# A change to a kernel

A Trainium2 kernel in raw Bass. Each change is traced through the code before it is run; then its result is given, and at the end why.

## The inputs

From the reference program:

~~~python
kernel_name = 'mk_cond_resid_d2_seqx_r2_135c8f'
~~~

The reference program's inputs, by name, type and shape:

~~~text
x: float32 [64, 128, 2048]
itok_B_0_15: int32 [64]
itok_B_78_3631: int32 [64]
L0_cond_weights: float32 [16, 128, 128]
L1_cond_log_dt: float32 [128]
L1_cond_C: float32 [128, 64, 2]
L1_cond_log_A_real: float32 [128, 64]
L1_cond_A_imag: float32 [128, 64]
L1_cond_D: float32 [128]
~~~

## The kernel

This version passes the check below. Parts that the changes do not touch are left out, as marked.

~~~python
import math
from contextlib import ExitStack
import concourse.bass as bass
from concourse import mybir
F32 = mybir.dt.float32
F16 = mybir.dt.float16
I32 = mybir.dt.int32
U8 = mybir.dt.uint8
ALU = mybir.AluOpType
ACT = mybir.ActivationFunctionType
P = 128
NB, H, T = 64, 128, 2048
NC = 16
# ... lines 14 to 22 stand in the diff
KS = 256.0
ROUND = 1.5 * 2.0 ** 23
TWO_PI_HI = 6.28125
TWO_PI_LO = 2 * math.pi - TWO_PI_HI
LN2_HI = 0.693359375
# ... lines 28 to 35 stand in the diff
LOOPS = (PAIRS - 4 - PEELED + 1) // UN
def ap(t, offset, dims, parts=P, first=0):
    width = 1
    for n in t.shape[1:]:
        width *= n
    return bass.AP(t, offset + first * width, [[width, parts]] + [list(d) for d in dims])
def build(nc, x, cond, length, w_in, log_dt, c_in, log_a, a_im, d_in, out):
    u_dram = nc.dram_tensor("u_scratch", [H, ROWS, NG, Q], F32, kind="Internal")
    k_dram = nc.dram_tensor("k_scratch", [H, 2, KROW], F16, kind="Internal")
    ctx = ExitStack()
    with ctx:
        def sb(name, shape, dt, where=ctx):
            return where.enter_context(nc.sbuf_tensor(name, shape, dt))
# ... lines 49 to 56 stand in the diff
        d_col = sb("d_col", [P, 1], F32)
        ident = sb("ident", [P, P], F32)
        sign = sb("sign", [P, P], F16)
        eyes = sb("eyes", [P, 2, NM], F16)
        lam_v = sb("lam_v", [P, H, 2, 2], F16)
        mask_i = sb("mask_i", [P, Q], I32)
# ... lines 63 to 73 stand in the diff
        u_t = [sb(f"u_t{i}", [P, 2, 2, 2, NG * ROWS], F16, rows) for i in range(3)]
# ... lines 75 to 81 stand in the diff
        turns = waves[:, NS:2 * NS, :]
        wide = [sb(f"wide{i}", [P, NS, H], F32, making) for i in range(4)]
        turns_r = sb("turns_r", [P, NS, H], F32, making)
        ex = [sb(f"ex{i}", [P, 2, H], F32, making) for i in range(3)]
        ex_i = sb("ex_i", [P, 2, H], I32, making)
        nat = [sb(f"nat{i}", [P, 2 * P], F32, making) for i in range(3)]
        logs = sb("logs", [P, 2, H], F32, making)
        exps = sb("exps", [P, 2, H], F32, making)
# ... lines 90 to 99 stand in the diff
        tables.close()
        sb("making_bytes", [P, (2 * NS + 1 + 5 * NS + 2 * NS) * H + 4 * 2 * H + 3 * 2 * P + 4 * H], F32)
        k_lhs = sb("k_lhs", [P, H, 16], F32)
# ... lines 103 to 105 left out
        ai, cr, ci, dec, e_re, omega, cycles, freq = (
            sb(n, [P, H], F32) for n in ("ai", "cr", "ci", "dec", "e_re", "omega", "cycles", "freq"))
        s_re, s_im, k_a, k_b, c_top = (sb(n, [P, H], F32) for n in ("s_re", "s_im", "k_a", "k_b", "c_top"))
        k_zero = sb("k_zero", [P, 1], F32)
        k_head = sb("k_head", [P, 2, P], F16)
        k_body = [sb(f"k_body{k}", [16, 2, HT, 16], F16) for k in range(2)]
        bank = ctx.enter_context(nc.psum_tensor("bank", [P, 8, 512], F32))
        s_in = [sem(f"s_in{i}") for i in range(5)]
        s_const, s_tr, s_dve, s_pool = (sem(n) for n in ("s_const", "s_tr", "s_dve", "s_pool"))
# ... lines 115 to 124 stand in the diff
        s_ut, s_uh, s_ul = (sem(n) for n in ("s_ut", "s_uh", "s_ul"))
        s_gx, s_gs, s_gh, s_g, s_lam, s_gt, s_gte = (
            sem(n) for n in ("s_gx", "s_gs", "s_gh", "s_g", "s_lam", "s_gt", "s_gte"))
        s_st, s_sth, s_stl = (sem(n) for n in ("s_st", "s_sth", "s_stl"))
        s_out, s_y, s_ov = (sem(n) for n in ("s_out", "s_y", "s_ov"))
        block = ctx.enter_context(nc.Block())
        class Chain:
            def __init__(self, eng, s):
                self.eng, self.s, self.n = eng, s, 0
            def __call__(self, ins):
# ... lines 135 to 149 stand in the diff
        def wait(eng, s, value):
# ... lines 151 to 159 stand in the diff
            sp.dma_start(nat[0][:, NM:P], log_a[:, :]).then_inc(s_in[0], 16)
            sp.dma_start(nat[1][:, 0:NM], a_im[:, :]).then_inc(s_in[0], 16)
            sp.dma_start(nat[1][:, NM:P], a_im[:, :]).then_inc(s_in[0], 16)
            sp.dma_start(nat[2][:, 0:P], c_in.rearrange("h n c -> h (n c)")).then_inc(s_in[0], 16)
            sp.dma_start(nat[2][:, P:2 * P], c_in.rearrange("h n c -> h (n c)")).then_inc(s_in[0], 16)
# ... lines 165 to 204 stand in the diff
                sp.dma_start(u_row[c % 6][:, :, :, :].rearrange("p h g q -> p h (g q)"),
                             u_dram.ap()[bass.ds(2 * (UN * i + c), 2), :, :, :].rearrange("h p g q -> p h (g q)"))\
                    .then_inc(s_row[c % 6], 16)
            def load_toeplitz(i, c):
                wait(sp, s_out, 4 * (UN * i + c - 2))
                src = bass.AP(k_dram, (UN * i + c) * (4 * KROW), [[1, P], [KROW, 4], [1, Q]])
# ... lines 211 to 226 stand in the diff
                    load_toeplitz(0, c)
            def slot(i, c):
                if has(i, c + 2):
                    load_toeplitz(i, c + 2)
                if has(i, c + 3):
                    load_u(i, c + 3)
                if has(i, c - 1):
# ... lines 234 to 240 stand in the diff
            do(pool.memset(ident[:, :], 0.0))
            do(pool.affine_select(out=ident[:, :], in_=ident[:, :], compare_op=ALU.not_equal, fill=1.0,
                                  base=0, pattern=[[-1, P]], channel_multiplier=1))
            for n in range(NS):
                do(pool.memset(p2[:, n:n + 1], 2.0 ** n))
            do(pool.memset(quarter_turn[:, :], math.pi / 2))
            do(pool.memset(sign[:, :], 0.0))
            do(pool.memset(eyes[:, :, :], 0.0))
            for lo, fill in ((0, 1.0), (NM, -1.0)):
                part = sign[lo:lo + NM, lo:lo + NM]
                do(pool.affine_select(out=part, in_=part, compare_op=ALU.not_equal, fill=fill,
                                      base=0, pattern=[[-1, NM]], channel_multiplier=1))
                for half in range(2):
                    part = eyes[lo:lo + NM, half, :]
# ... lines 255 to 261 stand in the diff
                wait(pool, s_g, n - 1)
                for dst, ta, tb in ((g_x, a_re, b_re), (g_y, a_imt, b_imt)):
                    for h in range(2):
                        o = (2 * n + h) * 16
                        pool.tensor_tensor(out=ap(dst[r], h * Q, [[16, 16], [1, 16]]),
                                           in0=ap(ta, o, [[1, 16], [0, 16]]),
                                           in1=ap(tb, o, [[0, 16], [1, 16]]), op=MUL).then_inc(s_gx, 1)
                pool.wait_ge(s_gx, 4 * n + 4)
                pool.tensor_tensor(out=g_x[r][:, :, :], in0=g_x[r][:, :, :], in1=g_y[r][:, :, :], op=SUB)\
# ... lines 271 to 278 stand in the diff
                pool.tensor_tensor(out=lam_sb[c % 2][:, :, :, :, :].rearrange("p h a k m -> p (h a) k m"),
                                   in0=ap(eyes, 0, [[0, 4], [NM, 2], [1, NM]]),
                                   in1=ap(lam_v, 8 * n, [[2, 4], [1, 2], [0, NM]]), op=MUL).then_inc(s_lam, 1)
# ... lines 282 to 297 stand in the diff
            pe.wait_ge(s_const, 2)
            pe.wait_ge(s_in[0], 96)
            srcs = [nat[0][:, 0:P], nat[1][:, 0:P],
                    ap(nat[2], 0, [[P, 2], [2, NM]]), ap(nat[2], 1, [[P, 2], [2, NM]])]
# ... lines 302 to 329 stand in the diff
                pe.wait_ge(s_g, n + 1)
                wait(pe, s_gte, 2 * n)
                for h in range(2):
# ... lines 333 to 339 stand in the diff
                q, g, n = k // NG, k % NG, UN * i + c
                if k == 0:
                    pe.wait_ge(s_row[c % 6], 16 * (i + c // 6 + 1))
                if g == 0:
                    wait(pe, s_ul, 4 * n + q - 1)
                h, tb = q // 2, q % 2
                last = pe.transpose(bank[:, 4 + q % 2, g * P:(g + 1) * P],
                                    u_row[c % 6][:, h, g, tb * P:(tb + 1) * P], ident[:, :])
                if g == NG - 1:
                    last.then_inc(s_ut, 1)
            SPLIT = ((0, 0), (1, 0), (0, 1))
            def inputs_to_state(i, c):
                n = UN * i + c
                pe.wait_ge(s_gte, 2 * n + 2)
                pe.wait_ge(s_ul, 4 * n + 4)
                wait(pe, s_stl, 7 * n)
# ... lines 356 to 363 stand in the diff
                n = UN * i + c
                pe.wait_ge(s_lam, n + 1)
                pe.wait_ge(s_sth, 7 * n + j)
                pe.wait_ge(s_stl, 7 * n + j)
                for h in range(2):
# ... lines 369 to 385 stand in the diff
                        lhs = u[:, h, tb, a, gr * ROWS:(gr + 1) * ROWS]
                        for b in range(2 - a):
# ... lines 388 to 400 stand in the diff
            transpose_g(0, 0)
            for k in range(16):
                transpose_u(0, 0, k)
# ... lines 404 to 428 stand in the diff
            act.dma_start(w_f[:, :, :], w_in.rearrange("s c d -> c s d")).then_inc(s_in[2], 16)
            def waves_of_turns():
# ... lines 431 to 433 left out
                act.wait_ge(s_abs, 1)
                act.activation(turns, turns, ACT.Abs).then_inc(s_abs, 1)
# ... lines 436 to 460 stand in the diff
                n = UN * i + c
                act.wait_ge(s_ut, 4 * n + q + 1)
                if q == 0:
                    wait(act, s_out, 4 * (n - 2))
                act.activation(u_t[c % 3][:, q // 2, q % 2, 0, :], bank[:, 4 + q % 2, :], ACT.Copy, scale=US)\
                    .then_inc(s_uh, 1)
            def g_hi(i, c):
# ... lines 468 to 474 stand in the diff
                    act.wait_ge(s_gt, 2 * n + h + 1)
                    wait(act, s_st, 7 * (n - 1) - 6)
                    act.activation(gt_sb[c % 2][:, h, :, :, :].rearrange("p a b m -> p (a b m)"),
                                   bank[:, 6 + h, :], ACT.Copy).then_inc(s_gte, 1)
            def state_hi(i, c, j):
                n = UN * i + c
                act.wait_ge(s_st, 7 * n + j)
                if j == 1:
                    wait(act, s_out, 4 * (n - 1))
                act.activation(state(st_sb[c % 2], 0, j), new_state(j), ACT.Copy).then_inc(s_sth, 1)
            def out_evac(i, c, v):
                n = UN * i + c
# ... lines 487 to 514 stand in the diff
            do = Chain(dve, s_dve)
            def ts(o, a, s1, s2, op0, op1=None):
                do(dve.tensor_scalar(o, a, s1, s2, op0, op1) if op1 else dve.tensor_scalar(o, a, s1, None, op0))
            def tt(o, a, b, op):
                do(dve.tensor_tensor(out=o, in0=a, in1=b, op=op))
            def stt(o, a, s, b, op0, op1):
                do(dve.scalar_tensor_tensor(out=o, in0=a, scalar=s, in1=b, op0=op0, op1=op1))
            def exponential(o, v, k, r, p, ki):
                ts(r, v, 88.0, -87.0, ALU.min, ALU.max)
                ts(k, r, 1 / math.log(2.0), ROUND, MUL, ADD)
                ts(k, k, ROUND, None, SUB)
                stt(r, k, -LN2_HI, r, MUL, ADD)
                stt(r, k, -LN2_LO, r, MUL, ADD)
                ts(p, r, 1 / 5040, None, MUL)
                for d in (720, 120, 24, 6, 2, 1):
                    stt(p, p, 1 / d, r, ADD, MUL)
                ts(ki, k, 127.0, 2.0 ** 23, ADD, MUL)
                stt(o, p, 1.0, ki.bitcast(F32), ADD, MUL)
            def rsqrt(y, d, t):
                ts(y.bitcast(I32), d.bitcast(I32), -0.5, float(0x5F3759DF), MUL, ADD)
                for _ in range(3):
                    tt(t, y, y, MUL)
# ... lines 537 to 550 stand in the diff
            do(dve.tensor_copy(e_re[:, :], exps[:, 1, :]))
            tt(om, ai[:, :], dt, MUL)
            stt(dec[:, :], exps[:, 1, :], -1.0, dt, MUL, MUL)
            ts(cy, om, 1 / (2 * math.pi), ROUND, MUL, ADD)
            ts(cy, cy, ROUND, None, SUB)
            stt(om, cy, -TWO_PI_HI, om, MUL, ADD)
            stt(om, cy, -TWO_PI_LO, om, MUL, ADD)
            ts(f, om, 1 / (2 * math.pi), None, MUL)
            dve.wait_ge(s_const, 12)
            tt(turns, ap(freq, 0, [[0, NS], [1, H]]), ap(p2, 0, [[1, NS], [0, H]]), MUL)
            ts(turns_r[:, :, :], turns, ROUND, ROUND, ADD, SUB)
            do(dve.tensor_tensor(out=turns, in0=turns, in1=turns_r[:, :, :], op=SUB))
            dve.sem_inc(s_turn, 1)
            r, k, p, ki = (w[:, :, :] for w in wide)
            amp = pw_re[:, :, :]
            tt(r, ap(dec, 0, [[0, NS], [1, H]]), ap(p2, 0, [[1, NS], [0, H]]), MUL)
# ... lines 567 to 639 left out
            for lo, sg in ((0, 1.0), (NM, -1.0)):
                part = slice(lo, lo + NM)
# ... lines 642 to 647 left out
            def product(dst, p1, f1, p2_, f2, op, z0, z, hn):
                for h0 in range(0, H, hn):
# ... lines 650 to 654 left out
                    tt(v(dst, z0), v(p1, 0), fac(*f1), MUL)
                    tt(tmp, v(p2_, 0), fac(*f2), MUL)
                    tt(v(dst, z0), v(dst, z0), tmp, op)
            for re, im, s0 in ((b_re, b_imt, 0), (a_re, a_imt, 4)):
                for lv in range(4):
                    z, fr, fi = 1 << lv, (pw_re, (s0 + lv) * H), (pw_im, (s0 + lv) * H)
                    hn = min(H, 256 // z)
                    product(re, re, fr, im, fi, SUB, z, z, hn)
                    product(im, re, fi, im, fr, ADD, z, z, hn)
            product(k_lhs, a_re, (k_a, 0), a_imt, (k_b, 0), ADD, 0, 16, 16)
            for lo, re_at, im_at, sg in ((0, 0, 1, 1.0), (NM, 1, 0, -1.0)):
                part = slice(lo, lo + NM)
                for at, t, s in ((re_at, pw_re, 1.0), (im_at, pw_im, sg)):
                    hi = ap(lam_v, at, [[4, H]], NM, lo)
# ... lines 669 to 694 stand in the diff
                dve.scalar_tensor_tensor(out=t[:, q // 2, q % 2, 1, :], in0=bank[:, 4 + q % 2, :], scalar=US,
                                         in1=t[:, q // 2, q % 2, 0, :], op0=MUL, op1=SUB).then_inc(s_ul, 1)
            def state_lo(i, c, j):
                dve.wait_ge(s_sth, 7 * (UN * i + c) + j)
                dve.tensor_tensor(out=state(st_sb[c % 2], 1, j), in0=new_state(j),
                                  in1=state(st_sb[c % 2], 0, j), op=SUB).then_inc(s_stl, 1)
            def overlay(i, c, v):
                dve.wait_ge(s_y, 4 * (UN * i + c) + v + 1)
                at = 4 * (c % 2) + v
                dve.memset(pad[0:1, at:at + 1], 0.0)
                g2 = slice(2 * (v % 2), 2 * (v % 2) + 2)
                dve.copy_predicated(o_sb[2 * (c % 2) + v // 2][:, g2, :].rearrange("p g (b t) -> p (g b) t", t=P),
# ... lines 707 to 724 stand in the diff
def kernel(**inputs):
    import numpy as _np
# ... lines 727 to 740 left out
~~~

## The check

Each version is built for the chip and then run in the instruction-level simulator with its race detector on. The run must end, and the outputs must be finite and agree with the reference within bounds. A version can fail by a data race, a semaphore race, a deadlock, NaN or inf, wrong values, a read of memory that it has not written, or a refusal by the build. The simulator fills memory that was never written with NaN and refuses most reads of bytes that still belong to an earlier tile.

## Change 1, to the kernel above

~~~diff
--- before.py
+++ after.py
@@ -14,9 +14,9 @@
 NM = 64
 Q = 256
 NJ = T // Q
-BG = 16
-NG = NB // BG
-ROWS = NJ * BG
+JJ = 2
+NG = NJ // JJ
+ROWS = JJ * NB
 HT = H // 2
 NS = 9
 US = 8.0
@@ -28,8 +28,11 @@
 LN2_LO = math.log(2.0) - LN2_HI
 KROW = 3 * P
 MUL, ADD, SUB = ALU.mult, ALU.add, ALU.subtract
-TAPS = 44
+TAPS = 30
+PIECES = 5
 WAVES = 4
+XS = 6
+STAGES = 4
 PAIRS = H // 2
 UN = 6
 PEELED = 3
@@ -49,8 +52,8 @@
         def sem(name):
             return ctx.enter_context(nc.semaphore(name))
         cond_sb = sb("cond_sb", [1, NB], I32)
-        len_i = sb("len_i", [P, NG], I32)
-        len_f = sb("len_f", [P, NG], F32)
+        len_i = sb("len_i", [P, 1], I32)
+        len_f = sb("len_f", [P, NG + 1], F32)
         row_i = sb("row_i", [P, 1], I32)
         row_f = sb("row_f", [P, 1], F32)
         pad = sb("pad", [P, 8], F32)
@@ -63,11 +66,11 @@
         mask = sb("mask", [P, NG, Q], U8)
         a_re, a_imt = (sb(f"alpha_{n}", [P, H, 16], F32) for n in ("re", "im"))
         b_re, b_imt = (sb(f"beta_{n}", [P, H, 16], F32) for n in ("re", "im"))
-        w_f = sb("w_f", [P, NC, H], F32)
         mixing = ExitStack()
-        x_f = [sb(f"x_f{i}", [P, T], F32, mixing) for i in range(4)]
-        stage = [sb(f"stage{i}", [P, NJ, 2, Q], F32, mixing) for i in range(3)]
-        w_buf = [sb(f"w_buf{i}", [P, H], F32, mixing) for i in range(4)]
+        w_f = sb("w_f", [P, NC, H], F32, mixing)
+        x_f = [sb(f"x_f{i}", [P, T], F32, mixing) for i in range(XS)]
+        stage = [sb(f"stage{i}", [P, JJ, NG, Q], F32, mixing) for i in range(STAGES)]
+        w_buf = [sb(f"w_buf{i}", [P, H], F32, mixing) for i in range(XS)]
         mixing.close()
         rows = ExitStack()
         u_row = [sb(f"u_row{i}", [P, 2, NG, Q], F32, rows) for i in range(6)]
@@ -75,7 +78,7 @@
         o_sb = [sb(f"o_sb{i}", [P, NG, Q], F32, rows) for i in range(4)]
         rows.close()
         top = ExitStack()
-        sb("mixing_bytes", [P, max(4 * T + 3 * NJ * 2 * Q + 4 * H,
+        sb("mixing_bytes", [P, max((XS + STAGES) * T + (XS + NC) * H,
                                    6 * 2 * NG * Q + 3 * 4 * NG * ROWS + 4 * NG * Q)], F32)
         making = ExitStack()
         waves = sb("waves", [P, 2 * NS + 1, H], F32, making)
@@ -90,10 +93,10 @@
         pw_re, pw_im = (sb(f"pw_{n}", [P, NS, H], F32, making) for n in ("re", "im"))
         making.close()
         tables = ExitStack()
-        st_sb = [sb(f"st_sb{i}", [P, 2, 2, NG, NJ, BG], F16, tables) for i in range(2)]
+        st_sb = [sb(f"st_sb{i}", [P, 2, 2, NG * ROWS], F16, tables) for i in range(2)]
         g_x = [sb(f"g_x{i}", [P, 2, Q], F32, tables) for i in range(2)]
         g_y = [sb(f"g_y{i}", [P, 2, Q], F32, tables) for i in range(2)]
-        g_sb = [sb(f"g_sb{i}", [P, 2, 2, Q], F16, tables) for i in range(3)]
+        g_sb = [sb(f"g_sb{i}", [P, 2, 2, Q], F16, tables) for i in range(6)]
         gt_sb = [sb(f"gt_sb{i}", [P, 2, 2, 2, P], F16, tables) for i in range(2)]
         lam_sb = [sb(f"lam_sb{i}", [P, 2, 2, 2, NM], F16, tables) for i in range(2)]
         toep = [sb(f"toep{i}", [P, 2, 2, Q], F16, tables) for i in range(3)]
@@ -115,10 +118,10 @@
         s_turn, s_wave, s_abs, s_wi = (sem(n) for n in ("s_turn", "s_wave", "s_abs", "s_wi"))
         s_tab, s_msk, s_zero = (sem(n) for n in ("s_tab", "s_msk", "s_zero"))
         s_km, s_kh, s_kl, s_kd = (sem(n) for n in ("s_km", "s_kh", "s_kl", "s_kd"))
-        s_x = [sem(f"s_x{i}") for i in range(4)]
-        s_w = [sem(f"s_w{i}") for i in range(4)]
+        s_x = [sem(f"s_x{i}") for i in range(XS)]
+        s_w = [sem(f"s_w{i}") for i in range(XS)]
         s_mm, s_ev = sem("s_mm"), sem("s_ev")
-        s_us = [sem(f"s_us{i}") for i in range(3)]
+        s_us = [sem(f"s_us{i}") for i in range(STAGES)]
         s_row = [sem(f"s_row{i}") for i in range(6)]
         s_store = [sem(f"s_store{i}") for i in range(4)]
         s_t = [sem(f"s_t{i}") for i in range(3)]
@@ -135,15 +138,13 @@
                 ins.then_inc(self.s, 1)
                 self.n += 1
                 self.eng.wait_ge(self.s, self.n)
-        def batch(n):
-            return (n % NG) * BG + n // NG
         def slots(eng, body):
             for c in range(PEELED):
                 body(0, c)
             with eng.Fori(0, LOOPS) as i:
                 for c in range(PEELED, PEELED + UN):
                     body(i, c)
-            for c in range(UN * LOOPS + PEELED, PAIRS + 1):
+            for c in range(UN * LOOPS + PEELED, PAIRS + 2):
                 body(0, c)
         def has(i, c):
             return not isinstance(i, int) or 0 <= c < PAIRS
@@ -151,9 +152,9 @@
             if not isinstance(value, int) or value > 0:
                 eng.wait_ge(s, value)
         def state(t, part, j):
-            return ap(t, part * NG * ROWS + j * BG, [[2 * NG * ROWS, 2], [ROWS, NG], [1, BG]])
+            return ap(t, part * NG * ROWS + j * NB, [[2 * NG * ROWS, 2], [1, NB]])
         def new_state(j):
-            return bank[:, 0:2, (j - 1) * NB:j * NB].rearrange("p h (g b) -> p h g b", b=BG)
+            return bank[:, 0:2, (j - 1) * NB:j * NB]
         @block.sync
         def _(sp):
             sp.dma_start(nat[0][:, 0:NM], log_a[:, :]).then_inc(s_in[0], 16)
@@ -165,40 +166,32 @@
             sp.dma_start(cond_sb[:, :], cond.rearrange("(a b) -> a b", a=1)).then_inc(s_in[3], 16)
             sp.dma_start(logs[:, 0, :], log_dt.partition_broadcast(P)).then_inc(s_in[1], 16)
             def load_x(n):
-                wait(sp, s_mm, n - 3)
-                sp.dma_start(x_f[n % 4][:, :], x[batch(n), :, :]).then_inc(s_x[n % 4], 16)
+                wait(sp, s_mm, n - XS + 1)
+                sp.dma_start(x_f[n % XS][:, :], x[n, :, :]).then_inc(s_x[n % XS], 16)
             def load_w(n):
-                sel = sp.value_load(cond_sb[0:1, batch(n):batch(n) + 1], min_val=0, max_val=NC - 1)
-                wait(sp, s_mm, n - 3)
-                sp.dma_start(w_buf[n % 4][:, :], ap(w_f, sel * H, [[1, H]])).then_inc(s_w[n % 4], 16)
-            def store_u(m):
-                sp.wait_ge(s_ev, 4 * (m + 1))
-                dst = bass.AP(u_dram, (m // 2 * NG + m % 2 * 2) * Q,
-                              [[ROWS * NG * Q, H], [BG * NG * Q, NJ], [1, 2 * Q]])
-                sp.dma_start(dst, stage[m % 3][:, :, :, :].rearrange("p j g t -> p j (g t)")).then_inc(s_us[m % 3], 16)
-            for n in range(4):
+                sel = sp.value_load(cond_sb[0:1, n:n + 1], min_val=0, max_val=NC - 1)
+                wait(sp, s_mm, n - XS + 1)
+                sp.dma_start(w_buf[n % XS][:, :], ap(w_f, sel * H, [[1, H]])).then_inc(s_w[n % XS], 16)
+            def store_u(n):
+                sp.wait_ge(s_ev, 2 * (n + 1))
+                dst = bass.AP(u_dram, n * NG * Q, [[ROWS * NG * Q, H], [NB * NG * Q, JJ], [1, NG * Q]])
+                sp.dma_start(dst, stage[n % STAGES][:, :, :, :].rearrange("p j a t -> p j (a t)"))\
+                    .then_inc(s_us[n % STAGES], 16)
+            for n in range(XS):
                 load_x(n)
-            for j in range(NJ):
-                sp.dma_start(len_i[j * BG:(j + 1) * BG, :], length.rearrange("(g b) -> b g", b=BG),
+            sp.wait_ge(s_in[3], 16)
+            sp.wait_ge(s_wi, 1)
+            for n in range(XS):
+                load_w(n)
+            for j in range(JJ):
+                sp.dma_start(len_i[j * NB:(j + 1) * NB, :], length.rearrange("(b a) -> b a", a=1),
                              allow_slow_non_contiguous=True).then_inc(s_in[4], 16)
             sp.dma_start(d_col[:, :], d_in.rearrange("(h a) -> h a", a=1)).then_inc(s_in[4], 16)
-            sp.wait_ge(s_in[3], 16)
-            sp.wait_ge(s_wi, 1)
-            for n in range(4):
-                load_w(n)
             for n in range(NB):
-                if n + 4 < NB:
-                    load_x(n + 4)
-                    load_w(n + 4)
-                if n % 2:
-                    store_u(n // 2)
-                if n == TAPS + 4:
-                    for k in range(2):
-                        sp.wait_ge(s_kl, k + 1)
-                        for part in range(2):
-                            dst = bass.AP(k_dram, (2 * HT * k + part) * KROW + P, [[16, 16], [2 * KROW, HT], [1, 16]])
-                            sp.dma_start(dst, k_body[k][:, part, :, :]).then_inc(s_kd, 16)
-                    sp.dma_start(k_dram.ap()[:, :, 0:P], k_head[:, :, :]).then_inc(s_kd, 16)
+                if 1 <= n <= NB - XS:
+                    load_x(n + XS - 1)
+                    load_w(n + XS - 1)
+                store_u(n)
             def load_u(i, c):
                 if c >= 6 or not isinstance(i, int):
                     sp.wait_ge(s_ov, 4 * (UN * i + c - 5))
@@ -211,16 +204,16 @@
                 sp.dma_start(toep[c % 3][:, :, :, :].rearrange("p h a t -> p (h a) t"), src)\
                     .then_inc(s_t[c % 3], 16)
             def store_out(i, c):
-                for v in range(4):
-                    wait(sp, s_ov, 4 * (UN * i + c) + v + 1)
-                    for g in (2 * (v % 2), 2 * (v % 2) + 1):
-                        dst = bass.AP(out.tensor, (2 * (UN * i + c) + v // 2) * T + g * (BG * H * T),
-                                      [[Q, NJ], [H * T, BG], [1, Q]])
-                        sp.dma_start(dst, o_sb[2 * (c % 2) + v // 2][:, g, :])\
-                            .then_inc(s_store[2 * (c % 2) + v // 2], 16)
+                for h in range(2):
+                    o = 2 * (c % 2) + h
+                    sp.wait_ge(s_ov, 4 * (UN * i + c) + 2 * h + 2)
+                    for j in range(JJ):
+                        dst = bass.AP(out.tensor, (2 * (UN * i + c) + h) * T + j * Q,
+                                      [[H * T, NB], [JJ * Q, NG], [1, Q]])
+                        sp.dma_start(dst, o_sb[o][j * NB:(j + 1) * NB, :, :]).then_inc(s_store[o], 16)
             sp.wait_ge(s_kd, 80)
-            for r in range(3):
-                sp.wait_ge(s_us[r], 16 * len(range(r, NB // 2, 3)))
+            for r in range(STAGES):
+                sp.wait_ge(s_us[r], 16 * len(range(r, NB, STAGES)))
             for c in range(3):
                 load_u(0, c)
                 if c < 2:
@@ -234,7 +227,7 @@
                     store_out(i, c - 1)
             slots(sp, slot)
             for o in range(4):
-                sp.wait_ge(s_store[o], 64 * (PAIRS // 2))
+                sp.wait_ge(s_store[o], 32 * (PAIRS // 2))
         @block.gpsimd
         def _(pool):
             do = Chain(pool, s_const)
@@ -255,7 +248,7 @@
                     do(pool.affine_select(out=part, in_=part, compare_op=ALU.not_equal, fill=1.0,
                                           base=0, pattern=[[-1, NM]], channel_multiplier=1))
             do(pool.iota(mask_i[:, :], pattern=[[1, Q]], base=0, channel_multiplier=0))
-            do(pool.iota(row_i[:, :], pattern=[[0, 1]], base=0, channel_multiplier=Q // BG))
+            do(pool.iota(row_i[:, :], pattern=[[0, 1]], base=0, channel_multiplier=Q // NB))
             pool.sem_inc(s_msk, 1)
             def outer(i, c):
                 r, n = c % 2, UN * i + c
@@ -271,8 +264,8 @@
                     .then_inc(s_gs, 1)
             def outer_lo(i, c):
                 pool.wait_ge(s_gh, UN * i + c + 1)
-                pool.tensor_tensor(out=g_sb[c % 3][:, :, 1, :], in0=g_x[c % 2][:, :, :],
-                                   in1=g_sb[c % 3][:, :, 0, :], op=SUB).then_inc(s_g, 1)
+                pool.tensor_tensor(out=g_sb[c % 6][:, :, 1, :], in0=g_x[c % 2][:, :, :],
+                                   in1=g_sb[c % 6][:, :, 0, :], op=SUB).then_inc(s_g, 1)
             def make_lambda(i, c):
                 n = UN * i + c
                 wait(pool, s_st, 7 * (n - 1))
@@ -282,16 +275,27 @@
             pool.wait_ge(s_tab, 1)
             do2 = Chain(pool, s_pool)
             for t in st_sb:
-                do2(pool.memset(t[:, :, :, :, 0, :], 0.0))
+                do2(pool.memset(t[:, :, :, 0:NB], 0.0))
             pool.sem_inc(s_zero, 1)
-            outer(0, 0)
-            make_lambda(0, 0)
-            outer_lo(0, 0)
+            for c in range(2):
+                outer(0, c)
+                if c == 0:
+                    make_lambda(0, 0)
+                outer_lo(0, c)
+            for k in range(2):
+                pool.wait_ge(s_kl, 2 * k + 2)
+                for part in range(2):
+                    dst = bass.AP(k_dram, (2 * HT * k + part) * KROW + P, [[16, 16], [2 * KROW, HT], [1, 16]])
+                    pool.dma_start(dst, k_body[k][:, part, :, :]).then_inc(s_kd, 16)
+            pool.wait_ge(s_kl, PIECES)
+            pool.dma_start(k_dram.ap()[:, :, 0:P], k_head[:, :, :]).then_inc(s_kd, 16)
             def slot(i, c):
+                if has(i, c + 2):
+                    outer(i, c + 2)
                 if has(i, c + 1):
-                    outer(i, c + 1)
                     make_lambda(i, c + 1)
-                    outer_lo(i, c + 1)
+                if has(i, c + 2):
+                    outer_lo(i, c + 2)
             slots(pool, slot)
         @block.tensor
         def _(pe):
@@ -302,28 +306,30 @@
             for k, src in enumerate(srcs):
                 last = pe.transpose(bank[:, 4 + k, 0:P], src, ident[:, :])
             last.then_inc(s_tr, 1)
-            def taps():
-                pe.wait_ge(s_tab, 1)
-                pe.wait_ge(s_ev, 2 * TAPS)
-                for h in range(H):
-                    last = pe.matmul(bank[0:16, h // 32, (h % 32) * 16:(h % 32 + 1) * 16],
-                                     k_lhs[:, h, :], b_re[:, h, :], start=True, stop=True)
-                    if h == HT - 1:
-                        last.then_inc(s_km, 1)
-                last = pe.matmul(bank[:, 4, 0:1], c_top[:, :], b_re[:, 0, 0:1], start=True, stop=True)
+            def taps(piece, b):
+                if piece == 0:
+                    pe.wait_ge(s_tab, 1)
+                if piece < PIECES - 1:
+                    for h in range(32):
+                        last = pe.matmul(bank[0:16, b, h * 16:(h + 1) * 16], k_lhs[:, 32 * piece + h, :],
+                                         b_re[:, 32 * piece + h, :], start=True, stop=True)
+                else:
+                    last = pe.matmul(bank[:, b, 0:1], c_top[:, :], b_re[:, 0, 0:1], start=True, stop=True)
                 last.then_inc(s_km, 1)
             for n in range(NB):
-                if n == TAPS:
-                    taps()
-                    pe.wait_ge(s_kl, 2)
                 if n == 1:
                     pe.wait_ge(s_dve, 4)
-                pe.wait_ge(s_x[n % 4], 16 * (n // 4 + 1))
-                pe.wait_ge(s_w[n % 4], 16 * (n // 4 + 1))
                 wait(pe, s_ev, 2 * (n - 1))
-                for k in range(4):
-                    last = pe.matmul(bank[:, 4 * (n % 2) + k, :], w_buf[n % 4][:, :],
-                                     x_f[n % 4][:, k * 512:(k + 1) * 512], start=True, stop=True)
+                piece = n - TAPS
+                if 0 <= piece < PIECES:
+                    taps(piece, 4 * (n % 2))
+                pe.wait_ge(s_x[n % XS], 16 * (n // XS + 1))
+                pe.wait_ge(s_w[n % XS], 16 * (n // XS + 1))
+                for k in (1, 2, 3, 0):
+                    if k == 0 and 0 <= piece < PIECES:
+                        pe.wait_ge(s_kl, piece + 1)
+                    last = pe.matmul(bank[:, 4 * (n % 2) + k, :], w_buf[n % XS][:, :],
+                                     x_f[n % XS][:, k * 512:(k + 1) * 512], start=True, stop=True)
                 last.then_inc(s_mm, 1)
             def transpose_g(i, c):
                 n = UN * i + c
@@ -333,7 +339,7 @@
                     for tb in range(2):
                         for part in range(2):
                             last = pe.matmul(bank[:, 6 + h, (2 * tb + part) * P:(2 * tb + part + 1) * P],
-                                             g_sb[c % 3][:, h, part, (1 - tb) * P:(2 - tb) * P], sign[:, :],
+                                             g_sb[c % 6][:, h, part, (1 - tb) * P:(2 - tb) * P], sign[:, :],
                                              start=True, stop=True)
                     last.then_inc(s_gt, 1)
             def transpose_u(i, c, k):
@@ -356,8 +362,7 @@
                 for h in range(2):
                     for m, (tb, (a, b)) in enumerate((tb, ab) for tb in range(2) for ab in SPLIT):
                         last = pe.matmul(bank[:, h, 0:(NJ - 1) * NB], gt_sb[c % 2][:, h, tb, a, :],
-                                         ap(u_t[c % 3], ((2 * h + tb) * 2 + b) * NG * ROWS,
-                                            [[BG, NJ - 1], [ROWS, NG], [1, BG]]),
+                                         u_t[c % 3][:, h, tb, b, 0:(NJ - 1) * NB],
                                          start=(m == 0), stop=(m == 5))
                 last.then_inc(s_st, 1)
             def advance(i, c, j):
@@ -369,17 +374,20 @@
                     for m, (a, b) in enumerate(SPLIT):
                         last = pe.matmul(bank[:, h, j * NB:(j + 1) * NB],
                                          lam_sb[c % 2][:, h, a, :, :].rearrange("p k m -> p (k m)"),
-                                         st_sb[c % 2][:, h, b, :, j, :], start=False, stop=(m == 2),
+                                         st_sb[c % 2][:, h, b, j * NB:(j + 1) * NB], start=False, stop=(m == 2),
                                          skip_group_check=True)
                 last.then_inc(s_st, 1)
             def out_part(i, c, k, between):
                 h, gr, n = k // NG, k % NG, UN * i + c
-                u, g, t, st = u_t[c % 3], g_sb[c % 3], toep[c % 3], st_sb[c % 2]
+                u, g, t, st = u_t[c % 3], g_sb[c % 6], toep[c % 3], st_sb[c % 2]
                 y, col = 2 + (k // 2) % 2, (gr % 2) * Q
                 if k == 0:
                     pe.wait_ge(s_t[c % 3], 16 * (2 * i + c // 3 + 1))
                 if k % 2 == 0:
                     wait(pe, s_y, 4 * n + k // 2 - 1)
+                if h == 0:
+                    pe.wait_ge(s_sth, 7 * n + JJ * gr + 1)
+                    pe.wait_ge(s_stl, 7 * n + JJ * gr + 1)
                 first = True
                 for tb in range(2):
                     for a in range(2):
@@ -388,13 +396,13 @@
                             pe.matmul(bank[:, y, col + tb * P:col + Q], lhs, t[:, h, b, 0:Q - tb * P],
                                       start=first, stop=False, skip_group_check=True)
                             if first:
-                                between(0)
+                                between(2 * k)
                             first = False
                 for m, (a, b) in enumerate(SPLIT):
-                    last = pe.matmul(bank[:, y, col:col + Q], st[:, h, a, gr, :, :].rearrange("p j b -> p (j b)"),
+                    last = pe.matmul(bank[:, y, col:col + Q], st[:, h, a, gr * ROWS:(gr + 1) * ROWS],
                                      g[:, h, b, :], start=False, stop=(m == 2), skip_group_check=True)
-                    if m < 2:
-                        between(1 + m)
+                    if m == 0:
+                        between(2 * k + 1)
                 if k % 2 == 1:
                     last.then_inc(s_out, 1)
             pe.wait_ge(s_ev, 2 * NB)
@@ -404,25 +412,21 @@
             pe.wait_ge(s_zero, 1)
             def slot(i, c):
                 now, before, after = has(i, c), has(i, c - 1), has(i, c + 1)
-                if now:
-                    inputs_to_state(i, c)
+                def between(k):
+                    if after:
+                        transpose_u(i, c + 1, k)
                 for k in range(8):
-                    def between(m):
-                        at = 3 * k + m
-                        if after and at < 16:
-                            transpose_u(i, c + 1, at)
-                    if k == 6 and after:
+                    if k == 2 and now:
+                        inputs_to_state(i, c)
+                    if k == 5 and after:
                         transpose_g(i, c + 1)
                     if before:
-                        if k == 0:
-                            wait(pe, s_sth, 7 * (UN * i + c))
-                            wait(pe, s_stl, 7 * (UN * i + c))
                         out_part(i, c - 1, k, between)
                     else:
-                        for m in range(3):
-                            between(m)
-                    if now and k < NJ - 2:
-                        advance(i, c, k + 1)
+                        between(2 * k)
+                        between(2 * k + 1)
+                    if now and k >= 2:
+                        advance(i, c, k - 1)
             slots(pe, slot)
         @block.scalar
         def _(act):
@@ -436,25 +440,21 @@
                 act.wait_ge(s_abs, 2)
                 act.activation(turns, turns, ACT.Sin, scale=-6.283185, bias=quarter_turn[:, 0:1])\
                     .then_inc(s_wave, 1)
-            def taps_hi(shot):
-                act.wait_ge(s_km, shot + 1)
-                act.activation(k_body[shot][:, 0, :, :].rearrange("p h a -> p (h a)"),
-                               bank[0:16, 2 * shot:2 * shot + 2, :].rearrange("p a b -> p (a b)"), ACT.Copy)\
-                    .then_inc(s_kh, 1)
+            def taps_hi(piece, b):
+                act.wait_ge(s_km, piece + 1)
+                half = slice(32 * (piece % 2), 32 * (piece % 2) + 32)
+                act.activation(k_body[piece // 2][:, 0, half, :].rearrange("p h a -> p (h a)"),
+                               bank[0:16, b, :], ACT.Copy).then_inc(s_kh, 1)
             act.wait_ge(s_const, 12)
             for n in range(NB):
-                if n == TAPS:
-                    taps_hi(0)
-                    taps_hi(1)
+                if TAPS <= n < TAPS + PIECES - 1:
+                    taps_hi(n - TAPS, 4 * (n % 2))
                 act.wait_ge(s_mm, n + 1)
-                m = n // 2
-                if n % 2 == 0:
-                    wait(act, s_us[m % 3], 16 * (m // 3))
-                for k in range(2):
-                    act.activation(stage[m % 3][:, 4 * k:4 * k + 4, n % 2, :].rearrange("p j (b t) -> p j b t", t=P),
-                                   bank[:, 4 * (n % 2) + 2 * k:4 * (n % 2) + 2 * k + 2, :]
-                                   .rearrange("p a (j b t) -> p (a j) b t", b=2, t=P)[:, :, :, ::-1],
-                                   ACT.Copy).then_inc(s_ev, 1)
+                wait(act, s_us[n % STAGES], 16 * (n // STAGES))
+                mixed = bank[:, 4 * (n % 2):4 * (n % 2) + 4, :].rearrange("p a (j b t) -> p j a b t", b=2, t=P)
+                for j in range(JJ):
+                    act.activation(stage[n % STAGES][:, j, :, :].rearrange("p a (b t) -> p a b t", t=P),
+                                   mixed[:, j, :, :, ::-1], ACT.Copy).then_inc(s_ev, 1)
                 if n == WAVES:
                     waves_of_turns()
             def u_hi(i, c, q):
@@ -468,7 +468,7 @@
                 n = UN * i + c
                 act.wait_ge(s_gs, n + 1)
                 wait(act, s_out, 4 * (n - 2))
-                act.activation(g_sb[c % 3][:, :, 0, :], g_x[c % 2][:, :, :], ACT.Copy).then_inc(s_gh, 1)
+                act.activation(g_sb[c % 6][:, :, 0, :], g_x[c % 2][:, :, :], ACT.Copy).then_inc(s_gh, 1)
             def evac_gt(i, c):
                 n = UN * i + c
                 for h in range(2):
@@ -487,28 +487,30 @@
                 o = 2 * (c % 2) + v // 2
                 act.wait_ge(s_out, 4 * n + v + 1)
                 if v % 2 == 0 and (c >= 2 or not isinstance(i, int)):
-                    act.wait_ge(s_store[o], 64 * (UN // 2 * i + c // 2))
+                    act.wait_ge(s_store[o], 32 * (UN // 2 * i + c // 2))
                 act.activation(o_sb[o][:, 2 * (v % 2):2 * (v % 2) + 2, :].rearrange("p g t -> p (g t)"),
                                bank[:, 2 + v % 2, :], ACT.Copy, scale=1.0 / (US * KS)).then_inc(s_y, 1)
             g_hi(0, 0)
+            g_hi(0, 1)
             evac_gt(0, 0)
-            for q in range(4):
+            for q in range(3):
                 u_hi(0, 0, q)
             def slot(i, c):
-                now, before, after = has(i, c), has(i, c - 1), has(i, c + 1)
-                for what in ("s1", "s2", "s3", "u0", "o0", "s4", "u1", "s5", "u2", "o1", "g", "s6", "s7",
-                             "u3", "o2", "t", "o3"):
-                    k = int(what[1:] or 0)
-                    if what[0] == "s" and now:
-                        state_hi(i, c, k)
-                    if what[0] == "u" and after:
-                        u_hi(i, c + 1, k)
-                    if what[0] == "o" and before:
-                        out_evac(i, c - 1, k)
-                    if what[0] == "g" and after:
-                        g_hi(i, c + 1)
-                    if what[0] == "t" and after:
-                        evac_gt(i, c + 1)
+                for what, of, k in (("s", c - 1, 7), ("u", c, 3), ("o", c - 2, 3), ("g", c + 2, 0), ("u", c + 1, 0),
+                                    ("o", c - 1, 0), ("s", c, 1), ("s", c, 2), ("u", c + 1, 1), ("s", c, 3),
+                                    ("o", c - 1, 1), ("s", c, 4), ("t", c + 1, 0), ("s", c, 5), ("u", c + 1, 2),
+                                    ("s", c, 6), ("o", c - 1, 2)):
+                    if has(i, of):
+                        if what == "s":
+                            state_hi(i, of, k)
+                        elif what == "u":
+                            u_hi(i, of, k)
+                        elif what == "o":
+                            out_evac(i, of, k)
+                        elif what == "g":
+                            g_hi(i, of)
+                        else:
+                            evac_gt(i, of)
             slots(act, slot)
         @block.vector
         def _(dve):
@@ -537,14 +539,14 @@
                     tt(t, t, d, MUL)
                     ts(t, t, -0.5, 1.5, MUL, ADD)
                     tt(y, y, t, MUL)
+            dve.wait_ge(s_in[2], 16)
+            dve.wait_ge(s_const, 2)
+            dve.tensor_tensor(out=w_f[:, :, :], in0=w_f[:, :, :], in1=ap(ident, 0, [[0, NC], [1, P]]), op=ADD)\
+                .then_inc(s_wi, 1)
             dve.wait_ge(s_tr, 1)
             do(dve.tensor_copy(logs[:, 1, :], bank[:, 4, 0:P]))
             for k, t in enumerate((ai, cr, ci)):
                 do(dve.tensor_copy(t[:, :], bank[:, 5 + k, 0:P]))
-            dve.wait_ge(s_in[2], 16)
-            dve.wait_ge(s_const, 2)
-            dve.tensor_tensor(out=w_f[:, :, :], in0=w_f[:, :, :], in1=ap(ident, 0, [[0, NC], [1, P]]), op=ADD)\
-                .then_inc(s_wi, 1)
             dve.wait_ge(s_in[1], 16)
             exponential(exps[:, :, :], logs[:, :, :], *(t[:, :, :] for t in ex), ex_i[:, :, :])
             dt, om, cy, f = exps[:, 0, :], omega[:, :], cycles[:, :], freq[:, :]
@@ -669,26 +671,29 @@
                     ts(hi, t[part, NS - 1, :], s, None, MUL)
                     stt(ap(lam_v, 2 + at, [[4, H]], NM, lo), t[part, NS - 1, :], s, hi, MUL, SUB)
             dve.sem_inc(s_tab, 1)
-            dve.wait_ge(s_in[4], 16 * (NJ + 1))
-            do(dve.tensor_copy(len_f[:, :], len_i[:, :]))
+            dve.wait_ge(s_in[4], 16 * (JJ + 1))
+            do(dve.tensor_copy(len_f[:, NG:NG + 1], len_i[:, :]))
             ts(d_col[:, :], d_col[:, :], KS, KS, MUL, ADD)
             dve.wait_ge(s_msk, 1)
-            ts(row_i[:, :], row_i[:, :], NJ * Q - Q, None, ALU.bitwise_and)
+            ts(row_i[:, :], row_i[:, :], Q, None, ALU.bitwise_and)
             do(dve.tensor_copy(row_f[:, :], row_i[:, :]))
+            tt(len_f[:, NG:NG + 1], len_f[:, NG:NG + 1], row_f[:, :], SUB)
             for g in range(NG):
-                tt(len_f[:, g:g + 1], len_f[:, g:g + 1], row_f[:, :], SUB)
+                ts(len_f[:, g:g + 1], len_f[:, NG:NG + 1], float(-g * JJ * Q), None, ADD)
                 ts(mask[:, g, :], mask_i[:, :], len_f[:, g:g + 1], None, ALU.is_ge)
-            for shot in range(2):
-                dve.wait_ge(s_kh, shot + 1)
-                do(dve.tensor_tensor(out=k_body[shot][:, 1, :, :].rearrange("p h a -> p (h a)"),
-                                     in0=bank[0:16, 2 * shot:2 * shot + 2, :].rearrange("p a b -> p (a b)"),
-                                     in1=k_body[shot][:, 0, :, :].rearrange("p h a -> p (h a)"), op=SUB))
-                if shot:
-                    do(dve.memset(k_head[:, :, :], 0.0))
-                    tt(k_zero[:, 0:1], bank[:, 4, 0:1], d_col[:, :], ADD)
-                    do(dve.tensor_copy(k_head[:, 0, P - 1:P], k_zero[:, 0:1]))
-                    tt(k_head[:, 1, P - 1:P], k_zero[:, 0:1], k_head[:, 0, P - 1:P], SUB)
-                dve.sem_inc(s_kl, 1)
+            for piece in range(PIECES - 1):
+                dve.wait_ge(s_kh, piece + 1)
+                half = slice(32 * (piece % 2), 32 * (piece % 2) + 32)
+                dve.tensor_tensor(out=k_body[piece // 2][:, 1, half, :].rearrange("p h a -> p (h a)"),
+                                  in0=bank[0:16, 4 * ((TAPS + piece) % 2), :],
+                                  in1=k_body[piece // 2][:, 0, half, :].rearrange("p h a -> p (h a)"), op=SUB)\
+                    .then_inc(s_kl, 1)
+            do(dve.memset(k_head[:, :, :], 0.0))
+            dve.wait_ge(s_km, PIECES)
+            tt(k_zero[:, 0:1], bank[:, 4 * ((TAPS + PIECES - 1) % 2), 0:1], d_col[:, :], ADD)
+            do(dve.tensor_copy(k_head[:, 0, P - 1:P], k_zero[:, 0:1]))
+            tt(k_head[:, 1, P - 1:P], k_zero[:, 0:1], k_head[:, 0, P - 1:P], SUB)
+            dve.sem_inc(s_kl, 1)
             def u_lo(i, c, q):
                 dve.wait_ge(s_uh, 4 * (UN * i + c) + q + 1)
                 t = u_t[c % 3]
@@ -707,18 +712,19 @@
                                     mask[:, g2, :].rearrange("p g (b t) -> p (g b) t", t=P),
                                     u_row[c % 6][:, v // 2, g2, :].rearrange("p g (b t) -> p (g b) t", t=P)[:, :, ::-1])\
                     .then_inc(s_ov, 1)
-            for q in range(4):
+            for q in range(3):
                 u_lo(0, 0, q)
             def slot(i, c):
-                now, before, after = has(i, c), has(i, c - 1), has(i, c + 1)
-                for what in ("s1", "s2", "s3", "u0", "o0", "s4", "u1", "s5", "u2", "o1", "s6", "s7", "u3", "o2", "o3"):
-                    k2 = int(what[1:])
-                    if what[0] == "s" and now:
-                        state_lo(i, c, k2)
-                    if what[0] == "u" and after:
-                        u_lo(i, c + 1, k2)
-                    if what[0] == "o" and before:
-                        overlay(i, c - 1, k2)
+                for what, of, k in (("s", c - 1, 7), ("u", c, 3), ("o", c - 2, 3), ("u", c + 1, 0), ("o", c - 1, 0),
+                                    ("s", c, 1), ("s", c, 2), ("s", c, 3), ("u", c + 1, 1), ("s", c, 4),
+                                    ("o", c - 1, 1), ("s", c, 5), ("u", c + 1, 2), ("s", c, 6), ("o", c - 1, 2)):
+                    if has(i, of):
+                        if what == "s":
+                            state_lo(i, of, k)
+                        elif what == "u":
+                            u_lo(i, of, k)
+                        else:
+                            overlay(i, of, k)
             slots(dve, slot)
 _INS = ["x", "itok_B_0_15", "itok_B_78_3631", "L0_cond_weights", "L1_cond_log_dt", "L1_cond_C",
         "L1_cond_log_A_real", "L1_cond_A_imag", "L1_cond_D"]
~~~

### Trace

1. Hunks in diff order.
- Constants: `BG` is replaced by `JJ = 2`; `NG = 4`, `ROWS = 128`; `TAPS = 30`, `PIECES = 5`, `XS = 6`, `STAGES = 4`.
- Buffers: `len_i` and `len_f` are reshaped. `w_f` moves into `mixing`. There are six `x_f` and `w_buf`, four `stage`, and six `g_sb`; `st_sb` is flattened.
- Semaphores: `s_x`, `s_w` and `s_us` are resized. `slots` gets one more tail slot (`PAIRS + 2`). `state` and `new_state` are re-indexed.
- SP: loads run six ahead, there is one store per batch, the `k_dram` stores are gone, and `store_out` works per head.
- Pool: `outer` and `outer_lo` run two pairs ahead, and the `k_dram` stores arrive here.
- PE: taps come in five pieces. `inputs_to_state` moves to k=2, `advance` to k>=2, and `transpose_g` to k=5.
- ACT and DVE: `taps_hi` works per piece, the `w_f` add moves earlier, the masks are rebuilt, and the slot orders change.

2. Is there space? `mixing_bytes` was max(20992, 22528) words plus 2048 for `w_f`, which is 98304 bytes. It is now max(23296, 22528) words, or 93184 bytes. The tables hold `st_sb` 8192, `g_x` 4096, `g_y` 4096, `g_sb` 12288, `gt_sb` 4096, `lam_sb` 2048 and `toep` 6144 bytes, 40960 in all. That sits under the 51200 bytes of `making_bytes`. The layout shrinks.

3. Is `w_f` overwritten by `u_row` while still in use? `load_u` comes after `sp.wait_ge(s_us[r], 16 * len(range(r, NB, STAGES)))`. Those stores follow `s_ev`, then `s_mm`, then `s_w`, so every read of `w_f`, `w_buf` and `x_f` has completed.

4. Load rotation: at n=1, `load_x(6)` waits `s_mm >= 1` and reuses slot 0, last used by batch 0. At n=58, `load_x(63)` waits 58 and reuses slot 3, last used by batch 57. On `stage`, ACT at n=4 waits `s_us[0] >= 16`. There is one DMA in flight per semaphore, so partial increments cannot mix.

5. Layout: time is (a, j, q), and `mixed` reads `p a (j b t) -> p j a b t`. DRAM row j*64+b matches the `NB * NG * Q` stride. For the masks, `channel_multiplier` is 4, and AND with 256 gives 0 for p<64 and 256 above; subtracting g*512 matches a. `s_in[4]` receives 2+1 DMAs, which is 48. These agree.

6. The moved `w_f` add needs `s_in[2]` and `s_const >= 2`. It is not part of `do`, so `pe.wait_ge(s_dve, 4)` still counts the log copy and three table copies out of banks 4-7.

7. Taps. At n=30 PE waits `s_ev >= 58`, so batch 28 is out of banks 0-3. Piece 0 fills bank 0, then k=1,2,3 use banks 1-3, and `pe.wait_ge(s_kl, 1)` guards k=0. ACT reads bank 0 after `s_km >= 1` and DVE after `s_kh >= 1`. At n=31 the same happens in bank 4. At n=34 piece 4 uses bank 0, DVE waits `s_km >= 5`, and PE waits `s_kl >= 5`. No two engines share a bank unordered.

8. Does Pool block this? `outer_lo(0, 0)` waits for `s_gh`, which ACT raises only after its mixing loop. Mixing needs nothing later from Pool, so it finishes; Pool then issues 4+1 stores, giving `s_kd` = 80. The `k_body` reads follow `s_kl` 2 and 4. This closes.

9. Slot 0. PE passes k=0 and k=1 with u transposes for pair 1. At k=2 `inputs_to_state(0, 0)` waits `s_ul >= 4`, served by ACT and DVE items `("u", c, 3)`. `g_hi(0, 2)` waits `4 * (2 - 2)` = 0, so no wait is emitted. Advances 1..6 run at k=2..7 and bring `s_st` to 7. `transpose_g(0, 1)` at k=5 needs `s_g >= 2`, given by Pool's prologue, and `s_gte >= 2`, given by `evac_gt(0, 0)`. Slot 0 completes.

10. Slot 1 on ACT. The order is `("s", c - 1, 7)`, `("u", c, 3)`, `("o", c - 2, 3)` (absent), `("g", c + 2, 0)`, `("u", c + 1, 0)`, `("o", c - 1, 0)`. The call is `g_hi(0, 3)` with n=3. Its kept line `wait(act, s_out, 4 * (n - 2))` becomes `s_out >= 4`. The distance 2 suited three `g_sb` slots and a call one pair ahead; the call is now two ahead. Can `s_out` reach 4 while ACT stands there?

11. `s_out` rises only in `out_part`, at odd k. PE slot 1 runs `out_part(0, 0, k, ...)`. At k=0 and k=2 the `s_y` targets are -1 and 0, so there is no wait; k=1 and k=3 make `s_out` 2. At k=2, `inputs_to_state(0, 1)` needs `s_ul >= 8`, which the earlier `("u", c, 3)` supplies. At k=4, `wait(pe, s_y, 4 * n + k // 2 - 1)` with n=0 requires `s_y >= 1`.

12. `s_y` is raised only by `out_evac`. The first such call is `out_evac(0, 0, 0)`, item `("o", c - 1, 0)` of ACT's slot 1, behind the blocked `g_hi(0, 3)`. PE may stop even sooner: at k=2 the transposes for q=1 of pair 2 need `s_ul >= 8`, which is met, but after k=2 `advance(0, 1, 1)` needs `s_sth >= 8`. That comes from `("s", c, 1)`, also behind `g_hi`. PE therefore stops at the end of k=2, with `s_out` at 1. This corrects step 11: k=3 is not reached.

13. Can another engine free it? Pool's `outer(0, 3)` supplies `s_gs >= 4` once `s_g >= 2`, so that part of `g_hi` is satisfied. Pool then waits at `outer_lo(0, 3)` for `s_gh >= 4`, which ACT would give. DVE waits on `s_uh` or `s_sth`, also from ACT. SP only moves data and never raises `s_out`. Nothing outside the cycle increments `s_out`, on any timing.

14. The remaining places: `store_out` waits `s_ov` 2 and 4 per pair and emits two DMAs per head, matching 32 per reuse. The six `g_sb` slots leave ample room, so the old wait is not needed for safety; it only closes the cycle. Race suspicions on the mixing side closed in steps 3, 4 and 7.

15. Forecast: the build finds space and mixing completes. In slot 1, ACT waits for all four outputs of pair 0, while PE needs ACT's later state copy and output evacuation to produce them. This is certain on every schedule, so a deadlock is expected first.

Verdict before the run: it deadlocks (chance of passing: 3 in 100).

### Result

The version deadlocked.

~~~text
DeadlockException: Deadlock detected!
simulate(): machine quiescent with 34 timeline(s) still parked — deadlock:
  core 0 I-1410: parked on SemWait { wait: SyncWait { sync_type: semaphore, id: 164, ant_name: Some("s_out"), wait_mode: sem_ge_imm, wait_value: Some(4), wait_reg: None }, receive_overhead_ns: 0 }
  core 0 I-1916: parked on SemWait { wait: SyncWait { sync_type: semaphore, id: 156, ant_name: Some("s_gh"), wait_mode: sem_ge_imm, wait_value: Some(4), wait_reg: None }, receive_overhead_ns: 35 }
  core 0 I-3097: parked on SemWait { wait: SyncWait { sync_type: semaphore, id: 162, ant_name: Some("s_sth"), wait_mode: sem_ge_imm, wait_value: Some(8), wait_reg: None }, receive_overhead_ns: 12 }
  core 0 I-6436: parked on SemWait { wait: SyncWait { sync_type: semaphore, id: 164, ant_name: Some("s_out"), wait_mode: sem_ge_imm, wait_value: Some(4), wait_reg: None }, receive_overhead_ns: 8 }
[cut]
~~~

## Trying a fix

Steps 10 to 12 found it. I-1410 on `s_out` 4 fits `g_hi(0, 3)`, and `s_sth` 8 is `advance(0, 1, 1)`; `s_gh` 4 is `outer_lo(0, 3)`. The message is cut. With six `g_sb` slots, only pair n-6 must be finished: `4 * (n - 5)`.

~~~diff
--- before.py
+++ after.py
@@ -468,5 +468,5 @@
                 n = UN * i + c
                 act.wait_ge(s_gs, n + 1)
-                wait(act, s_out, 4 * (n - 2))
+                wait(act, s_out, 4 * (n - 5))
                 act.activation(g_sb[c % 6][:, :, 0, :], g_x[c % 2][:, :, :], ACT.Copy).then_inc(s_gh, 1)
             def evac_gt(i, c):
~~~

At slot c the new target is `4 * (c - 3)`, already reached before `("o", c - 2, 3)` ends, so the cycle is gone; in the loop the smallest target is 0. Slot reuse stays guarded, and `g_x` keeps its `s_g` wait. The slot orders of PE, ACT, DVE and Pool follow without another cycle, and other rotations match their waits. The remaining risk is a race or wrong value hidden by the deadlock, perhaps resting on left-out lines. Chance of passing: 85 in 100.

The patched version passed the check.

The pass confirms that `4 * (n - 5)` lets every slot finish in the simulator; the patched version was not run on a chip. The try's match of I-1410 with `g_hi(0, 3)` was too quick: two parked waits, I-1410 and I-6436, ask `s_out` for 4, and so do two places in the code that come first in their engines' streams, `g_hi(0, 3)` on ACT and `load_toeplitz(0, 3)` on SP. The message names no engine; if the numbers follow the order of the code, with SP's block before Pool's and ACT's after PE's, I-1410 is SP's wait and I-6436 is the one in `g_hi(0, 3)`. SP's wait only follows from the cycle, since SP raises nothing that the cycle lacks. The patch cures the fault and gives up no overlap and no part of the change: `g_sb` reuse at distance six stays guarded. The run does not show that this wait is needed, since `("o", c - 2, 3)` already asks for more. The code shows no other place to mend.

## Why change 1 failed

The deciding rule is in the code: ACT's in-order stream may not wait for an increment that depends on its own later instructions. Before the change, `g_hi(i, c + 1)` asked in slot c for 4 * (c - 1), outputs only through pair c-2, which needed nothing later from ACT. The same semaphore cycle would hang a chip (not run).

The trace in hindsight. The forecast was right. Steps 10 to 13 decided it, and step 12 corrected step 11, which had let PE reach k=3. The message shows the wait targets; the engines and the value of `s_out` come from the code. Step 14 rightly judged the old wait unneeded for safety, since ACT's earlier `out_evac` orders the reuse. The patched version's pass agrees with the space, mixing, taps and store closures of steps 2 to 8 and 14; the failing run alone stopped too early to test the later slots.

To carry over. When a producer is moved earlier or its buffer ring changes size, recompute its reuse wait for the new distance, and check in the first slots that the increments it asks for do not depend on later instructions of the same engine.
